# A change to a kernel

A Trainium2 kernel in Tile. Each change is traced through the code before it is run; then its result is given, and at the end why.

## The inputs

From the reference program:

~~~python
kernel_name = 'mk_macaron_d1_jaxref_r8_ac37a9'
_drawn_inputs = setup_inputs
def setup_inputs(seed: int=0):
    np.random.seed(seed)
    _w = jnp.asarray
    def _L0_attn_setup():
        import jax, jax.numpy as jnp
        import numpy as np
        D_MODEL = 128
        NUM_HEADS = 16
        D_K = D_MODEL // NUM_HEADS
        BATCH, SEQ = (2, 256)
        key = jax.random.key(seed)
        k = jax.random.split(key, 5)
        std = np.sqrt(2.0 / (D_MODEL + D_MODEL)).astype(np.float32)
        return {'x': jax.random.normal(k[0], (BATCH, SEQ, D_MODEL), dtype=jnp.float32), 'WQ': jax.random.normal(k[1], (D_MODEL, D_MODEL), dtype=jnp.float32) * std, 'WK': jax.random.normal(k[2], (D_MODEL, D_MODEL), dtype=jnp.float32) * std, 'WV': jax.random.normal(k[3], (D_MODEL, D_MODEL), dtype=jnp.float32) * std, 'WO': jax.random.normal(k[4], (D_MODEL, D_MODEL), dtype=jnp.float32) * std}
    _L0_attn_in = _L0_attn_setup()
    def _L0_ffn_setup():
        import jax, jax.numpy as jnp
        import numpy as np
        B, T, D, H, E, TOPK = (2, 256, 128, 256, 8, 2)
        key = jax.random.key(seed)
        ks = jax.random.split(key, 5)
        s_in = 1.0 / np.sqrt(D)
        s_hid = 1.0 / np.sqrt(H)
        return {'x': jax.random.normal(ks[0], (B, T, D), dtype=jnp.float32), 'gate_w': jax.random.normal(ks[1], (E, D), dtype=jnp.float32) * s_in, 'w1': jax.random.normal(ks[2], (E, H, D), dtype=jnp.float32) * s_in, 'w2': jax.random.normal(ks[3], (E, D, H), dtype=jnp.float32) * s_hid, 'w3': jax.random.normal(ks[4], (E, H, D), dtype=jnp.float32) * s_in}
    _L0_ffn_in = _L0_ffn_setup()
    _d = {'L0_attn_x': _L0_attn_in['x'], 'L0_attn_WQ': _L0_attn_in['WQ'], 'L0_attn_WK': _L0_attn_in['WK'], 'L0_attn_WV': _L0_attn_in['WV'], 'L0_attn_WO': _L0_attn_in['WO'], 'L0_ffn_gate_w': _L0_ffn_in['gate_w'], 'L0_ffn_w1': _L0_ffn_in['w1'], 'L0_ffn_w2': _L0_ffn_in['w2'], 'L0_ffn_w3': _L0_ffn_in['w3']}
    _x0 = _d['L0_attn_x']
    _d['L0_attn_x'] = jax.random.normal(jax.random.fold_in(jax.random.key(seed), 1), (16, 256, 128), dtype=_x0.dtype)
    del _x0
    return _d
def setup_inputs(seed=0):
    import zlib
    import numpy as np
    out = dict(_drawn_inputs(seed))
    spreads = {}
    factors = {}
    for name, (base, spread) in spreads.items():
        noise = np.random.default_rng([zlib.crc32(name.encode()), seed]).standard_normal(out[name].shape)
        drawn = base * np.exp(spread * noise) if base else spread * noise
        out[name] = jnp.asarray(drawn.astype(out[name].dtype))
    for name, factor in factors.items():
        out[name] = (out[name] * factor).astype(out[name].dtype)
    return out
~~~

## The kernel

This version passes the check below. Parts that the changes do not touch are left out, as marked.

~~~python
import itertools
from contextlib import ExitStack
from types import SimpleNamespace
import concourse.bass as bass
import concourse.tile as tile
from concourse import mybir
from concourse.bass import ts
from concourse.masks import make_identity
from concourse._compat import with_exitstack
FP = mybir.dt.float32
BF = mybir.dt.bfloat16
I32 = mybir.dt.int32
AF = mybir.ActivationFunctionType
ALU = mybir.AluOpType
AX = mybir.AxisListType
PSUM = bass.MemoryType.PSUM
P = 128
NB, SEQ, D = 16, 256, 128
NH, DK = 16, 8
NE, NHID = 8, 256
NHC = NHID // P
NG = NH // 4
SET = (0, 0, 0, 1)
FROM = ((0,) * 4, (DK,) * 4, (2 * DK,) * 4, (0, 0, DK, DK))
TOP = (24, 25, 26, 27)
BLK = 512
NBLK = NB * SEQ // BLK
TPB = BLK // P
NT = NB * SEQ // P
EPS = 1e-5
HT = NT // 2
JG = 3
NJG = 13
class InTurn:
    def __init__(self, *pools):
        self.pools = itertools.cycle(pools)
    def tile(self, *args, **kwargs):
        return next(self.pools).tile(*args, **kwargs)
class Part:
    def __init__(self, first, blocks, scratch):
        self.first, self.blocks = first, blocks
        self.ht = blocks * TPB
        self.nj = 2 * self.ht + NE - 1
        self.ng = -(-self.nj // JG)
        self.x, self.y = scratch
MASKED = -1e30
@with_exitstack
def macaron_kernel(
    ctx: ExitStack,
    tc: tile.TileContext,
    x: bass.AP,
    wq: bass.AP,
    wk: bass.AP,
    wv: bass.AP,
    wo: bass.AP,
    gate_w: bass.AP,
    w1: bass.AP,
    w3: bass.AP,
    w2: bass.AP,
    out: bass.AP,
):
    nc = tc.nc
    const = ctx.enter_context(tc.tile_pool(name="const", bufs=1))
    xpool = ctx.enter_context(tc.tile_pool(name="xpool", bufs=1))
    tpool = ctx.enter_context(tc.tile_pool(name="tpool", bufs=2))
    work = ctx.enter_context(tc.tile_pool(name="work", bufs=2))
    small = ctx.enter_context(tc.tile_pool(name="small", bufs=6))
    beginning = ExitStack()
    beginning.enter_context(
        tc.manual_schedule(
            engines={
                mybir.EngineType.PE,
                mybir.EngineType.Pool,
                mybir.EngineType.DVE,
                mybir.EngineType.Activation,
            }
        )
    )
    xs = []
    for t in range(NBLK):
        xs.append(xpool.tile([P, TPB, D], FP, tag=f"x{t}", name=f"x{t}"))
    def load_x(*blocks):
        for t in blocks:
            nc.sync.dma_start(
                out=xs[t], in_=x[ts(t, BLK), :].rearrange("(c p) d -> p c d", p=P)
            )
    def scratch(name, blocks):
        rows = Part(0, blocks, (None, None)).nj * P
        return tuple(tc.dram_tile([rows, D], FP, name=f"{name}_{s}") for s in "xy")
    places = [scratch(f"rows{i}", n) for i, n in enumerate((1, 3, 4))]
    ZW = 16
    zeros = const.tile([P, ZW * D], FP)
    nc.vector.memset(zeros, 0.0)
    def clear(i, queue=nc.sync):
        rows = places[i][0].rearrange("(p c) d -> p (c d)", p=P)
        n = rows.shape[1]
        for at in range(0, n, ZW * D):
            w = min(ZW * D, n - at)
            queue.dma_start(out=rows[:, at : at + w], in_=zeros[:, 0:w])
    gw_sb = const.tile([D, NE], FP)
    nc.scalar.dma_start(out=gw_sb, in_=gate_w)
    load_x(0, 1)
    clear(0)
    load_x(2, 3)
    w13_sb = const.tile([D, NE, 2, NHID], FP)
    w2_sb = const.tile([P, NHC, NE, D], FP)
    w13_f = w13_sb.rearrange("d e w h -> d (e w h)")
    w2_f = w2_sb.rearrange("p c e d -> p (c e d)")
    for n, w in enumerate((w1, w3)):
        nc.sync.dma_start(out=w13_sb[:, :, n, :], in_=w.rearrange("d (e h) -> d e h", h=NHID))
    nc.sync.dma_start(out=w2_sb, in_=w2)
    clear(1)
    load_x(4, 5, 6, 7)
    wq_in = const.tile([D, NG, 4, 32], FP)
    wk_in = const.tile([D, NG, 4, 32], FP)
    wv_sb = const.tile([D, D], FP)
    wo_sb = const.tile([D, D], FP)
    nc.sync.dma_start(out=wq_in.rearrange("d g i c -> d (g i c)"), in_=wq)
    nc.sync.dma_start(out=wk_in.rearrange("d g i c -> d (g i c)"), in_=wk)
    nc.sync.dma_start(out=wv_sb, in_=wv)
    nc.sync.dma_start(out=wo_sb, in_=wo)
    ident = const.tile([P, P], FP)
    make_identity(nc, ident)
    neg_half = const.tile([P, TPB], FP)
    nc.gpsimd.memset(neg_half, -0.5)
    rank = const.tile([P, HT, NE], FP)
    for e in range(NE):
        nc.gpsimd.memset(rank[:, :, e], float(NE - e))
    ones_b = const.tile([P, P], BF)
    nc.vector.memset(ones_b, 1.0)
    before_f = const.tile([P, P], FP)
    nc.gpsimd.memset(before_f, 1.0)
    nc.gpsimd.affine_select(
        out=before_f,
        in_=before_f,
# ... lines 136 to 141 left out
    before_b = const.tile([P, P], BF)
    nc.vector.tensor_scalar(before_b, before_f, -1.0, None, ALU.add)
    zero8 = const.tile([P, NE], FP)
    nc.vector.memset(zero8, 0.0)
    goes_on = {}
    for blocks in (1, 3, 4):
        n = blocks * TPB
        go = const.tile([P, NE, n], FP, tag=f"goes_on{n}", name=f"goes_on{n}")
        nc.gpsimd.memset(go.rearrange("p e t -> p (e t)"), 1.0)
        nc.gpsimd.memset(go[:, :, 0], 0.0)
        goes_on[n] = go.rearrange("p e t -> p (e t)")
    jgrid_i = const.tile([1, NJG * 4, NE], I32)
    nc.gpsimd.iota(
        jgrid_i, pattern=[[JG, NJG], [1, 4], [0, NE]], base=0, channel_multiplier=0
    )
    jgrid = const.tile([1, NJG * 4, NE], FP)
    nc.vector.tensor_copy(jgrid, jgrid_i)
    logits = const.tile([P, NT, NE], FP)
    placed, mpads, tops, vaugs = [], [], [], []
    def cleared(shape, tag):
        t = const.tile(shape, FP, tag=tag, name=tag)
        names = " ".join("abcd"[: len(shape) - 1])
        nc.scalar.copy(t.rearrange(f"p {names} -> p ({names})"), zeros[:, 0:1024])
        return t
    def value_columns(i):
        vaugs.append(cleared([P, 2, NH, 32], f"vaug{i}"))
    def value_ones(i):
        va = vaugs[i]
        va6 = va.rearrange("p k (j m i) c -> p (k j) m i c", j=2, m=2)
        for m in range(2):
            nc.gpsimd.memset(va6[:, :, m, :, 16 * m + DK], 1.0)
    for i in range(2):
        mpads.append(cleared([P, 2, NG, 4, 32], f"mpad{i}")[:, :, 0 : NG // 2])
        tops.append(const.tile([P, NG, 4, 3], FP, tag=f"top{i}", name=f"top{i}"))
    for i in range(2):
        value_columns(i)
    def moments(t):
        return finished(moments_in_steps(t))
    def finished(steps):
        while True:
            try:
                next(steps)
            except StopIteration as e:
                return e.value
    def moments_in_steps(t):
        xt = xs[t]
        st = small.tile([P, TPB, 6], FP, tag="bnst", name="st")
        mv = small.tile([P, TPB, 2], FP, tag="bnmv", name="mv")
# ... lines 190 to 194 left out
        ve = small.tile([P, TPB], FP, tag="ve", name="ve")
        nc.vector.tensor_scalar(ve, mv[:, :, 1], EPS, None, ALU.add)
        rstd = small.tile([P, TPB], FP, tag="rstd", name="rstd")
        nc.gpsimd.tensor_tensor(rstd, ve, neg_half, ALU.pow)
        return mv, rstd
    def normed_in_steps(t, mv, rstd):
        less = small.tile([P, TPB], FP, tag="less", name="less")
        nc.vector.scalar_tensor_tensor(less, mv[:, :, 0], -1.0, rstd, ALU.mult, ALU.mult)
        yield
        xn = xpool.tile([P, TPB, D], FP, tag=f"xn{t}", name=f"xn{t}")
# ... lines 205 to 215 left out
    def normed_by_scalar(t, mv, rstd, shared=False):
        less = small.tile([P, TPB], FP, tag="less", name="less")
        nc.vector.scalar_tensor_tensor(less, mv[:, :, 0], -1.0, rstd, ALU.mult, ALU.mult)
        xn = xpool.tile([P, TPB, D], FP, tag=f"xn{t}", name=f"xn{t}")
        for c in range(TPB):
            if shared and c >= TPB // 2:
                nc.vector.tensor_scalar(
# ... lines 223 to 226 left out
                    ALU.subtract,
                    ALU.mult,
                )
                continue
# ... lines 231 to 238 left out
    def norm_in_steps(t):
        mv, rstd = yield from moments_in_steps(t)
        yield
        return (yield from normed_in_steps(t, mv, rstd))
    def transposed(t, xn, ps, cuts=1):
        pt = ps.tile([P, BLK], FP, tag="misc", name="pt")
        for c in range(TPB):
            nc.tensor.transpose(pt[:, ts(c, P)], xn[:, c, :], ident)
        xnT = tpool.tile([D, BLK], FP, tag=f"xnT{t % 2}", name=f"xnT{t}")
        for h in range(cuts):
            w = BLK // cuts
            nc.scalar.copy(xnT[:, ts(h, w)], pt[:, ts(h, w)])
        return xnT
    untaken = {}
    def gate_logits(t, xnT, ps, late=False):
        pl = ps.tile([P, TPB, NE], FP, tag="misc", name="pl")
        for c in range(TPB):
            nc.tensor.matmul(
                out=pl[:, c, :], lhsT=xnT[:, ts(c, P)], rhs=gw_sb, start=True, stop=True
            )
        untaken[t] = pl
        if not late:
            take_logits(t)
    def take_logits(t):
        nc.vector.tensor_copy(logits[:, ts(t, TPB), :], untaken.pop(t))
    def route(part, ps):
        return finished(route_in_steps(part, ps))
    def route_in_steps(part, ps, fine=False, placed_at=None):
        ht = part.ht
        full = [P, ht, NE]
        lg = logits[:, part.first * TPB : part.first * TPB + ht, :]
        def new(name, shape=full, dt=FP, bufs=2):
            if ht in shape:
                at = shape.index(ht)
                big = work.tile(
                    shape[:at] + [HT] + shape[at + 1 :], dt, tag=f"g_{name}", name=name, bufs=bufs
                )
                return big[tuple([slice(None)] * at + [slice(0, ht)])]
            return work.tile(shape, dt, tag=f"g_{name}", name=name, bufs=bufs)
        def over(v):
            return v.unsqueeze(2).to_broadcast(full)
        def first_max(v, n):
            m = new(f"m{n}", [P, ht])
            nc.vector.tensor_reduce(m, v, AX.X, ALU.max)
            r = new(f"r{n}")
            nc.vector.tensor_tensor(r, v, over(m), ALU.is_equal)
            if fine:
                yield
            nc.vector.tensor_tensor(r, r, rank[:, 0:ht, :], ALU.mult)
            rm = new(f"rm{n}", [P, ht])
            nc.vector.tensor_reduce(rm, r, AX.X, ALU.max)
            hot = new(f"hot{n}")
# ... lines 291 to 293 left out
        yield
        rest = new("rest")
        nc.vector.scalar_tensor_tensor(rest, hot1, -3.0e38, lg, ALU.mult, ALU.add)
        m2, hot2 = yield from first_max(rest, 2)
        yield
        bf = work.tile([P, NE * HT], BF, tag="g_both", name="both")[:, 0 : NE * ht]
        both = bf.rearrange("p (e t) -> p t e", e=NE)
        nc.vector.tensor_tensor(both, hot1, hot2, ALU.add)
        d = new("d", [P, ht])
        nc.vector.tensor_tensor(d, m2, m1, ALU.subtract)
        yield
        pp = (ps or pools["side"]).tile([P, 2, NE * ht], FP, tag="misc", name="pc")
        for n, w in enumerate((ones_b, before_b)):
            nc.tensor.matmul(out=pp[:, n, :], lhsT=w, rhs=bf, start=True, stop=True)
        sums = work.tile([P, NE * HT], FP, tag="g_sums", name="sums")[:, 0 : NE * ht]
        nc.vector.tensor_tensor_scan(sums, goes_on[ht], pp[:, 0, :], 0.0, ALU.mult, ALU.add)
        ahead = work.tile([P, NE * HT], FP, tag="g_ahead", name="ahead")[:, 0 : NE * ht]
        nc.vector.tensor_tensor(ahead, sums, pp[:, 1, :], ALU.add)
        yield
        count = sums[:, ht - 1 :: ht]
        ci = new("ci", [P, NE], I32)
        nc.vector.tensor_scalar(ci, count, float(P - 1), None, ALU.add)
        nc.vector.tensor_scalar(ci, ci, 7, None, ALU.arith_shift_right)
        nt = new("nt", [P, NE])
        nc.vector.tensor_copy(nt, ci)
        upto = new("upto", [P, NE])
        nc.vector.tensor_tensor_scan(upto, nt, zero8, 0.0, ALU.add, ALU.add)
        base = new("base", [P, NE])
        nc.vector.tensor_tensor(base, upto, nt, ALU.subtract)
        yield
        ex = new("ex", [P, ht])
        nc.scalar.activation(ex, d, AF.Exp)
        row = new("row")
        nc.vector.scalar_tensor_tensor(
            row,
            base.unsqueeze(1).to_broadcast(full),
            float(P),
            ahead.rearrange("p (e t) -> p t e", e=NE),
            ALU.mult,
            ALU.add,
        )
        rows = new("rows", [P, 2, ht])
        pick = new("pick")
        for n, hot in enumerate((hot1, hot2)):
            if fine and n:
                yield
            nc.vector.tensor_tensor(pick, hot, row, ALU.mult)
            nc.vector.tensor_reduce(rows[:, n, :], pick, AX.X, ALU.add)
        rowi = new("rowi", [P, 2, ht], I32, bufs=3)
        nc.vector.tensor_copy(rowi, rows)
        if placed_at is not None:
            placed_at(rowi)
        yield
        grid = [1, part.ng * 4, NE]
        past = work.tile([1, NJG * 4, NE], FP, tag="g_past", name="past")[:, 0 : part.ng * 4, :]
        nc.vector.tensor_tensor(
            past,
            jgrid[:, 0 : part.ng * 4, :],
            upto[0:1, :].unsqueeze(1).to_broadcast(grid),
            ALU.is_ge,
        )
        if fine:
            yield
        ej = work.tile([1, NJG * 4], FP, tag="g_ej", name="ej")[:, 0 : part.ng * 4]
        nc.vector.tensor_reduce(ej, past, AX.X, ALU.add)
        eji = work.tile([1, NJG * 4], I32, tag="g_eji", name="eji", bufs=3)
        nc.vector.tensor_scalar(eji[:, 0 : part.ng * 4], ej, float(NE - 1), None, ALU.min)
        den = new("den", [P, ht])
        nc.vector.tensor_scalar(den, ex, 2.0, 2.0, ALU.mult, ALU.add)
        c = new("c", [P, 2, ht], bufs=3)
        nc.vector.reciprocal(c[:, 0, :], den)
        nc.vector.tensor_tensor(c[:, 1, :], ex, c[:, 0, :], ALU.mult)
        return rowi, eji, c
    def scatter(part, xns, rowi):
        key = f"scatter{groups[0]}"
        groups[0] += 1
        for t in range(part.ht):
            for n in range(2):
                i = nc.gpsimd.indirect_dma_start(
                    out=part.x,
                    out_offset=bass.IndirectOffsetOnAxis(ap=rowi[:, n, t : t + 1], axis=0),
                    in_=xns[part.first + t // TPB][:, t % TPB, :],
                    in_offset=None,
                )
                apart(i, key)
                yield
    groups = [0]
    def apart(i, key):
        tc.declare_no_dep(i.ins, group=key, reason="rows of their own")
        tc.add_to_no_dep_group(key, i.ins)
    def experts(part, eji):
        loaded, xTs, gs, es, ws = {}, {}, {}, {}, {}
        ys = {}
        def tiles(g):
            return min(JG, part.nj - g * JG)
        def load(g):
            xg = work.tile([P, JG, D], FP, tag="xg", name="xg", bufs=3)
            n = tiles(g)
            nc.sync.dma_start(
                out=xg[:, 0:n, :],
                in_=part.x[g * JG * P : (g * JG + n) * P, :].rearrange("(c p) d -> p c d", p=P),
            )
            loaded[g] = xg
        def turn(g):
            _, es[g] = nc.values_load_multi_w_load_instructions(
                eji[0:1, 4 * g : 4 * g + tiles(g)],
                engines=[mybir.EngineType.PE, mybir.EngineType.DVE],
                min_val=0,
                max_val=NE - 1,
                skip_runtime_bounds_check_because="the values are held within the experts",
            )
            px = made.banks.x.tile([P, JG, P], FP, tag="x", name="px")
            xg = loaded.pop(g)
            for c in range(tiles(g)):
                nc.tensor.transpose(px[:, c, :], xg[:, c, :], ident)
            xT = work.tile([D, JG, P], FP, tag="xgT", name="xgT", bufs=2)
            nc.scalar.copy(xT[:, 0 : tiles(g), :], px[:, 0 : tiles(g), :])
            xTs[g] = xT
        def weigh(j):
            g, c = divmod(j, JG)
            wt = work.tile([D, 2 * NHC, P], FP, tag="wt", name="wt", bufs=3)
            nc.vector.tensor_copy(
                wt.rearrange("d k h -> d (k h)"),
                w13_f[:, bass.ds(es[g][c] * (2 * NHID), 2 * NHID)],
            )
            ws[j] = wt
        def hidden(j):
            g, c = divmod(j, JG)
            ph = made.banks.h.tile([P, 2, NHC, P], FP, tag="h", name="ph")
            wt = ws.pop(j)
            for k in range(2 * NHC):
                nc.tensor.matmul(
                    out=ph[:, k // NHC, k % NHC, :],
                    lhsT=wt[:, k, :],
                    rhs=xTs[g][:, c, :],
                    start=True,
                    stop=True,
                )
            gt = work.tile([P, NHC, P], FP, tag="gt", name="gt", bufs=4)
            if made.by_tanh:
                nc.scalar.activation(gt, ph[:, 0], AF.Tanh, scale=0.5)
            else:
                nc.scalar.activation(gt, ph[:, 0], AF.Silu)
            gs[j] = gt
            return ph
        def gated(j, ph):
            gt = gs[j]
            if made.by_tanh:
                nc.vector.scalar_tensor_tensor(gt, gt, 1.0, ph[:, 0], ALU.add, ALU.mult)
                nc.vector.scalar_tensor_tensor(gt, gt, 0.5, ph[:, 1], ALU.mult, ALU.mult)
            else:
                nc.vector.tensor_tensor(gt, gt, ph[:, 1], ALU.mult)
        def project(j):
            g, c = divmod(j, JG)
            if c == 0:
                ys[g] = made.banks.y.tile([P, JG, D], FP, tag="y", name="py")
            gt = gs.pop(j)
            for hc in range(NHC):
                nc.tensor.matmul(
                    out=ys[g][:, c, :],
                    lhsT=gt[:, hc, :],
                    rhs=w2_f[:, bass.ds(es[g][c] * D + hc * (NE * D), D)],
                    start=(hc == 0),
                    stop=(hc == NHC - 1),
                )
            if c == tiles(g) - 1:
                n = c + 1
                yg = work.tile([P, JG, D], FP, tag="yg", name="yg", bufs=3)
                nc.scalar.copy(yg[:, 0:n, :], ys.pop(g)[:, 0:n, :])
                nc.scalar.dma_start(
                    out=part.y[g * JG * P : (g * JG + n) * P, :].rearrange(
                        "(c p) d -> p c d", p=P
                    ),
                    in_=yg[:, 0:n, :],
                )
        def fetch():
            load(0)
            load(1)
        def begin(banks):
            made.banks = banks
            turn(0)
            weigh(0)
            weigh(1)
            made.begun = True
        def run():
            for j in range(part.nj + 2):
                made.at = j
                ph = hidden(j) if j < part.nj else None
                if j < part.nj and j % JG == 0:
                    g = j // JG
                    if g + 2 < part.ng:
                        load(g + 2)
                    if g + 1 < part.ng:
                        turn(g + 1)
                if j + 2 < part.nj:
                    weigh(j + 2)
                if ph is not None:
                    gated(j, ph)
                if 0 <= j - 2:
                    project(j - 2)
                yield
        made = SimpleNamespace(part=part, fetch=fetch, begin=begin, tiles=run(), begun=False, by_tanh=False)
        return made
    def combine(part, rowi, c, after_block):
        late = []
        def add():
            t, n, yt = late.pop(0)
            b, k = divmod(t, TPB)
            xt = xs[part.first + b]
            nc.vector.scalar_tensor_tensor(
                xt[:, k, :], yt, c[:, n, t : t + 1], xt[:, k, :], ALU.mult, ALU.add
            )
            if k == TPB - 1 and n == 1:
                after_block(part.first + b)
        for t in range(part.ht):
            for n in range(2):
                yt = work.tile([P, D], FP, tag="yt", name="yt", bufs=8)
                nc.gpsimd.indirect_dma_start(
                    out=yt,
                    out_offset=None,
                    in_=part.y,
                    in_offset=bass.IndirectOffsetOnAxis(ap=rowi[:, n, t : t + 1], axis=0),
                )
                late.append((t, n, yt))
                if len(late) > 4:
                    add()
                yield
        while late:
            add()
    tick = const.tile([P, 1], FP)
    def every_other(transfers):
        for _ in transfers:
            yield
            yield
    def psum(stack, name, bufs, side=None):
        return stack.enter_context(tc.tile_pool(name=name, bufs=bufs, space=PSUM, side=side))
    def expert_banks(stack, one, hidden, side=None):
        return SimpleNamespace(
            x=psum(stack, "ps_x", one, side),
            h=psum(stack, "ps_h", hidden, side),
            y=psum(stack, "ps_y", one, side),
        )
    def manual():
        return tc.manual_schedule(
            engines={
                mybir.EngineType.PE,
                mybir.EngineType.Pool,
                mybir.EngineType.DVE,
                mybir.EngineType.Activation,
            }
        )
    pools = {}
    def experts_of(
# ... lines 547 to 552 left out
        then=None,
        opened=None,
        ahead=True,
    ):
        following = None
        def transfer():
            nc.gpsimd.memset(tick, 0.0)
            return next(beside, done)
        done = object()
        with opened or ExitStack() as stack:
            one = 1 if side[1] else 2
            if opened is None:
                banks = expert_banks(stack, one, 3 if side[1] else 4)
            else:
                banks = work.banks
                more = psum(stack, "ps_h2", 2)
                banks.h = InTurn(banks.h, more)
            if side[0]:
                pools["first"], pools["banks"] = psum(stack, "ps_f", 1), side[0]
            if side[1]:
                pools["side"] = psum(stack, "ps_m", side[1])
            stack.enter_context(manual())
            if not work.begun:
                work.fetch()
                work.begin(banks)
            work.banks = banks
            for _ in work.tiles:
                j = work.at
                for _ in range(pulls(j)):
                    next(aside, None)
                for _ in range(rate(j) if j >= 2 else 0):
                    transfer()
                if j == work.part.nj:
                    for _ in aside:
                        pass
                    while ahead and transfer() is not done:
                        pass
                    if then is not None:
                        following = then()
                        following.fetch()
                        following.begin(banks)
            while transfer() is not done:
                pass
        return following
    def attention(after):
        NP = NH // 2
        normed, ahead, xns, routes = {}, {}, {}, []
        qps, kps, qms = {}, {}, {}
        moves = []
        routing = [False]
        def ready(t):
            ahead[t] = yield from norm_in_steps(t)
            yield
        def project(b):
            if b % 2 == 0:
                normed[b // 2] = transposed(b // 2, ahead[b // 2], pools["side"])
                yield
            xT = normed[b // 2][:, ts(b % 2, SEQ)]
            qp = qps[b] = work.tile([P, NG, SEQ], FP, tag="qp", name="qp", bufs=3)
            kp = kps[b] = work.tile([P, 2, SEQ], FP, tag="kp", name="kp", bufs=3)
            def columns(i, pp):
                nc.tensor.matmul(out=pp, lhsT=placed[i], rhs=xT, start=True, stop=True)
            def both():
                pp = pools["side"].tile([P, SEQ], FP, tag="misc", name="ppb")
                columns(2, pp)
                nc.scalar.activation(qp[:, NG - 1, :], pp, AF.Copy, scale=q_own[:, NG - 1 : NG])
                for to, of in ((0, P // 2), (P // 2, 0)):
                    to, of = slice(to, to + P // 2), slice(of, of + P // 2)
                    nc.scalar.activation(
                        kp[to, 1, :], pp[of, :], AF.Identity, bias=k_bias[to, 1:2]
                    )
            pp = pools["side"].tile([P, SEQ], FP, tag="misc", name="ppq")
            columns(0, pp)
            for j in range(NG - 1):
                nc.scalar.activation(qp[:, j, :], pp, AF.Copy, scale=q_own[:, j : j + 1])
            yield
            pp = pools["side"].tile([P, SEQ], FP, tag="misc", name="ppk")
            columns(1, pp)
            nc.scalar.activation(kp[:, 0, :], pp, AF.Identity, bias=k_bias[:, 0:1])
            yield
            both()
            yield
            va = vaugs[b % 3]
            pv = pools["side"].tile([P, 2, D], FP, tag="misc", name="pv")
            for kt in range(2):
                nc.tensor.matmul(
                    out=pv[:, kt, :], lhsT=xT[:, ts(kt, P)], rhs=wv_sb, start=True, stop=True
                )
            va6 = va.rearrange("p k (j m i) c -> p (k j) m i c", j=2, m=2)
            pv6 = pv.rearrange("p k (j m i c) -> p (k j) m i c", j=2, m=2, i=4)
            for m in range(2):
                nc.scalar.copy(va6[:, :, m, :, 16 * m : 16 * m + DK], pv6[:, :, m, :, :])
            yield
        def first_scores(b, p, s):
            j, i0 = p // 2, 2 * (p % 2)
            qp, kp = qps[b], kps[b]
            for to, q, k in ((slice(0, 256), 1, slice(0, 256)), (slice(256, 384), 0, slice(0, 128))):
                for u in range(2):
                    r = slice(32 * (i0 + u), 32 * (i0 + u) + 32)
                    nc.tensor.matmul(
                        out=s[u][:, to],
                        lhsT=qp[r, j, ts(q, P)],
                        rhs=kp[r, SET[j], k],
                        start=(q == 1),
                        stop=False,
                    )
                yield
        def second_scores(b, p, s):
            j, i0 = p // 2, 2 * (p % 2)
            qm, kp = qms[b], kps[b]
            for to, k, q in ((slice(0, 128), 1, slice(128, 256)), (slice(128, 384), 0, slice(0, 256))):
                for u in range(2):
                    r = slice(32 * (i0 + u), 32 * (i0 + u) + 32)
                    nc.tensor.matmul(
                        out=s[:, u, to],
                        lhsT=kp[r, SET[j], ts(k, P)],
                        rhs=qm[r, j, q],
                        start=True,
                        stop=True,
                    )
                yield
        def maxima(b, p, s):
            j, i0 = p // 2, 2 * (p % 2)
            for u in range(2):
                nc.tensor.matmul(
                    out=s[u][:, 128:384], lhsT=ident_b, rhs=mask_qk, start=False, stop=True
                )
            for u in range(2):
# ... lines 681 to 686 left out
        def weights(s):
            pT = work.tile([P, 2, 384], FP, tag="pT", name="pT", bufs=5)
# ... lines 689 to 700 left out
        def scores(b, p):
            s2 = pools["second"].tile([P, 2, 512], FP, tag="w", name="sw") if b >= 0 else None
            s1 = None
            if b + 1 < NB:
                s1 = [pools["first"].tile([P, 512], FP, tag="m", name="sm", bufs=pools["banks"]) for _ in range(2)]
# ... lines 706 to 713 left out
        def gather_tops(b, jj):
            m, top = mpads[b % 2], tops[b % 2]
            def cols(q):
                return m[:, q, jj, :, TOP[2 * jj] : TOP[2 * jj] + 2].rearrange("p i j -> p j i")
            g = slice(2 * jj, 2 * jj + 2)
            nc.vector.tensor_tensor(cols(1), top[:, g, :, 0], top[:, g, :, 1], ALU.max)
            nc.vector.tensor_copy(cols(0), top[:, g, :, 2])
        def fold(b, jj):
            m = mpads[b % 2]
            if jj == 0:
                qms[b] = work.tile([P, NG, SEQ], FP, tag="qm", name="qm")
            pm = pools["side"].tile([P, SEQ], FP, tag="misc", name="pm")
            for q in range(2):
                nc.tensor.transpose(
                    pm[:, ts(q, P)], m[:, q, jj, :, :].rearrange("p i c -> p (i c)"), ident
                )
            for j in range(2 * jj, 2 * jj + 2):
                nc.vector.scalar_tensor_tensor(
# ... lines 732 to 734 left out
                    qps[b][:, j, :],
                    ALU.mult,
                    ALU.add,
                )
        def values(b, j, pTs, o):
            va = vaugs[b % 3]
            for kt, at, q in ((0, slice(128, 384), slice(0, 256)), (1, slice(0, 128), slice(128, 256))):
                for i in range(4):
                    nc.tensor.matmul(
                        out=o[32 * i : 32 * i + 32, j // 2, q],
                        lhsT=va[:, kt, 4 * j + i, :],
                        rhs=pTs[i // 2][:, i % 2, at],
                        start=(j % 2 == 0 and kt == 0),
                        stop=(j % 2 == 1 and kt == 1),
                    )
        def finish(b, o):
            oT = work.tile([P, 2, SEQ], FP, tag="oT", name="oT")
            nc.scalar.copy(oT, o)
            yield
            pq = pools["side"].tile([P, 2, 2, P], FP, tag="misc", name="pq")
            for q in range(2):
                for jj in range(2):
                    nc.tensor.transpose(pq[:, q, jj, :], oT[:, jj, ts(q, P)], ident)
            heads = pq.rearrange("p q j (i m c) -> p (q j) i m c", i=4, m=2)
            rc = small.tile([P, 4, 4, 2], FP, tag="rc", name="rc")
            nc.vector.reciprocal(rc, heads[:, :, :, :, DK])
            on = work.tile([P, 2, D], FP, tag="on", name="on")
            on6 = on.rearrange("p q (j m i c) -> p (q j) m i c", j=2, m=2, i=4)
            for m in range(2):
                nc.vector.tensor_tensor(
                    on6[:, :, m, :, :],
                    heads[:, :, :, m, 0:DK],
                    rc[:, :, :, m].unsqueeze(3).to_broadcast([P, 4, 4, DK]),
                    ALU.mult,
                )
            yield
            pt = pools["side"].tile([D, SEQ], FP, tag="misc", name="pt_o")
            for q in range(2):
                nc.tensor.transpose(pt[:, ts(q, P)], on[:, q, :], ident)
            onT = work.tile([D, SEQ], FP, tag="onT", name="onT")
            nc.scalar.copy(onT, pt)
            yield
            po = pools["side"].tile([P, 2, D], FP, tag="misc", name="po")
            for q in range(2):
                nc.tensor.matmul(
                    out=po[:, q, :], lhsT=onT[:, ts(q, P)], rhs=wo_sb, start=True, stop=True
                )
            xb = xs[b // 2][:, ts(b % 2, 2), :]
            nc.vector.tensor_tensor(xb, xb, po, ALU.add)
            if b % 2:
# ... lines 785 to 793 left out
                part = after[h]
                if t == part.first + part.blocks - 1:
                    routing[0] = True
                    yield
                    def move(rowi):
                        moves[0] = itertools.chain(moves[0], scatter(part, xns, rowi))
                    routes.append(
                        (yield from route_in_steps(part, None, True, move))
                    )
                    routing[0] = False
        coming_blocks = [None]
        def opening():
# ... lines 806 to 818 left out
        def steps(transfers, last_batch):
            moves.append(every_other(transfers))
            PROJECT = ((3, 5, 7), (1, 3))
            VALUES = ((4, 7), (4, 7))
            BLOCK = ((), (2, 3, 5, 6, 7))
            ENDED = ((2, 3, 4, 6, 7), (3, 6, 7))
            OLDER = ((), (1, 2, 3, 4, 5))
            ended, older, last = iter(()), iter(()), None
            coming = iter(())
            for b in range(NB):
# ... lines 829 to 835 left out
                for p in range(NP):
# ... lines 837 to 840 left out
                    if p == 0:
                        gather_tops(b, 1)
                        if last is not None:
                            values(b - 1, NG - 1, *last)
                            older = itertools.chain(older, ended)
                            ended = finish(b - 1, last[1])
# ... lines 847 to 857 left out
                    if p in ENDED[odd]:
                        next(ended, None)
                    if p in OLDER[odd] or routing[0] or b == NB - 1:
                        next(older, None)
                    if p in BLOCK[odd]:
# ... lines 863 to 865 left out
                    if p and p % 2 == 0:
                        if o is None:
                            o = pools["out"].tile([P, 2, SEQ], FP, tag="o", name="o")
                        values(b, p // 2 - 1, pTs[p - 2 : p], o)
                last = (pTs[NP - 2 :], o)
            values(NB - 1, NG - 1, *last)
            ending = finish(NB - 1, last[1])
            next(ending)
            return itertools.chain(older, ended, ending)
        return opening, steps, routes, moves
    ahead = [Part(0, 1, places[0]), Part(1, 3, places[1]), Part(4, 4, places[2])]
    after = [Part(0, 4, places[2]), Part(4, 3, places[1]), Part(7, 1, places[0])]
    stats, xns, xnTs, routes = {}, {}, {}, []
    def normed(t):
        xns[t] = normed_by_scalar(t, *stats[t])
    with tc.tile_pool(name="ps_first", bufs=8, space=PSUM) as ps:
        def turned(t, cuts=1):
            xnTs[t] = transposed(t, xns[t], ps, cuts)
        def gate(t):
            gate_logits(t, xnTs[t], ps, late=True)
        def some(steps, n):
            for _ in range(n):
                next(steps)
        stats[0] = moments(0)
        m1 = moments_in_steps(1)
        next(m1)
        xns[0] = normed_by_scalar(0, *stats[0], shared=True)
        stats[1] = finished(m1)
        turned(0, 2)
# ... lines 895 to 917 left out
        for _ in scatter(ahead[0], xns, routes[0][0]):
# ... lines 919 to 924 left out
        for n in range(6):
            next(second)
            nc.gpsimd.memset(tick, 0.0)
            if n % 2 and n < 4:
                t = ahead[2].first + n // 2
                stats[t] = moments(t)
    beginning.close()
    ident_b = const.tile([P, P], BF)
    mask_f = const.tile([P, P], FP)
    mask_two = const.tile([P, 2, P], BF)
    mask_qk = mask_two.rearrange("p i c -> p (i c)")
    own4 = const.tile([P, 4], FP)
    k_bias = const.tile([P, 2], FP)
    q_own = const.tile([P, NG], FP)
    top_own = const.tile([P, NG], FP)
    def constants():
        nc.vector.tensor_copy(ident_b, ident)
        nc.gpsimd.memset(mask_f, 0.0)
        nc.gpsimd.affine_select(
# ... lines 944 to 954 left out
        yield
        rows4 = ident.rearrange("p (i c) -> p i c", c=32)
        for j in range(NG):
            nc.vector.tensor_reduce(top_own[:, j : j + 1], ident[:, TOP[j] :: 32], AX.X, ALU.add)
        nc.vector.tensor_reduce(k_bias[:, 0:1], top_own[:, 0:3], AX.X, ALU.add, negate=True)
        nc.vector.tensor_reduce(k_bias[:, 1:2], top_own[:, 3:4], AX.X, ALU.add, negate=True)
        yield
        for j in range(NG):
# ... lines 963 to 969 left out
        w_sb = const.tile([D, 3, 4, 32], FP, tag="w_placed", name="w_placed")
        nc.gpsimd.memset(w_sb, 0.0)
        for n, w_in in enumerate((wq_in, wk_in)):
            for j in range(NG - 1):
                at = FROM[j][0]
                nc.gpsimd.tensor_copy(w_sb[:, n, :, at : at + DK], w_in[:, j, :, 0:DK])
            for h in range(2):
                at, to = FROM[NG - 1][2 * h], 2 * (h ^ n)
                nc.gpsimd.tensor_copy(
                    w_sb[:, 2, to : to + 2, at : at + DK],
                    w_in[:, NG - 1, 2 * h : 2 * h + 2, 0:DK],
                )
# ... lines 982 to 984 left out
    def others():
        part = ahead[2]
        blocks = range(part.first, part.first + part.blocks)
        for s in range(part.blocks + 2):
            t = part.first + s
            if t in blocks:
                normed(t)
            if t + 2 in blocks:
# ... lines 993 to 1001 left out
    def following(moves):
        while True:
            if next(moves[0], 0) is None:
                yield
            elif len(left_routes) == len(after):
                return
            else:
                yield
    def back(part, route, after_block):
        return combine(part, route[0], route[2], after_block)
    def store(t):
        nc.sync.dma_start(
            out=out[ts(t, BLK), :].rearrange("(c p) d -> p c d", p=P), in_=xs[t]
        )
    none = lambda t: None
    opening, steps, left_routes, left_moves = attention(after)
    tiles = experts(ahead[0], routes[0][1])
    tiles = experts_of(
        tiles,
        second,
        others(),
        (0, 2),
        rate=lambda j: 2,
        then=lambda: experts(ahead[1], routes[1][1]),
    )
    tiles = experts_of(
        tiles,
        scatter(ahead[2], xns, routes[2][0]),
        constants(),
        rate=lambda j: 2,
        then=lambda: experts(ahead[2], routes[2][1]),
# ... lines 1033 to 1048 left out
    def last_batch():
        if not behind:
            right.close()
            pools["side"] = one
            behind.append(experts(after[0], left_routes[0][1]))
            behind[0].by_tanh = True
            behind[0].fetch()
            return None
        behind[0].begin(expert_banks(opened, 1, 2, "right"))
        return lambda: next(behind[0].tiles)
# ... lines 1059 to 1062 left out
    tiles = experts_of(
        behind[0],
        following(left_moves),
        ending,
        (0, 2),
        rate=lambda j: 2,
# ... lines 1069 to 1071 left out
    tiles = experts_of(
        tiles,
        back(after[0], left_routes[0], store),
        then=lambda: experts(after[2], left_routes[2][1]),
        ahead=False,
    )
# ... lines 1078 to 1083 left out
    for _ in back(after[2], left_routes[2], store):
        pass
def kernel(**inputs):
# ... lines 1087 to 1089 left out
    def given(name):
        return np.asarray(inputs[f"L0_{name}"])
    def heads(w):
        padded = np.zeros((D, NH, 32), w.dtype)
        padded[:, :, :DK] = w.reshape(D, NH, DK)
        return padded.reshape(D, NH * 32)
# ... lines 1096 to 1108 left out
    for name, a in laid.items():
        a = np.ascontiguousarray(a)
        arrays[f"in_{name}"] = a
        args.append(
            nc.dram_tensor(f"in_{name}", a.shape, mybir.dt.from_np(a.dtype), kind="ExternalInput").ap()
        )
    args.append(nc.dram_tensor("out_y", (NB * SEQ, D), FP, kind="ExternalOutput").ap())
# ... lines 1116 to 1120 left out
~~~

## The check

Each version is built for the chip and then run in the instruction-level simulator with its race detector on. The run must end, and the outputs must be finite and agree with the reference within bounds. A version can fail by a data race, a semaphore race, a deadlock, NaN or inf, wrong values, a read of memory that it has not written, or a refusal by the build. The simulator fills memory that was never written with NaN and refuses most reads of bytes that still belong to an earlier tile. Tile gives a tile its slot at its first write; tiles of one tag take their slots in the order in which the code first writes them, while other ready work may be reordered; a deadlock over slots is found when the kernel is built.

## Change 1, to the kernel above

~~~diff
--- before.py
+++ after.py
@@ -31,6 +31,7 @@
 HT = NT // 2
 JG = 3
 NJG = 13
+SPARE = 3
 class InTurn:
     def __init__(self, *pools):
         self.pools = itertools.cycle(pools)
@@ -40,8 +41,10 @@
     def __init__(self, first, blocks, scratch):
         self.first, self.blocks = first, blocks
         self.ht = blocks * TPB
-        self.nj = 2 * self.ht + NE - 1
+        self.most = 2 * self.ht + NE - 1
+        self.nj = self.most - SPARE
         self.ng = -(-self.nj // JG)
+        self.grid = -(-self.most // JG)
         self.x, self.y = scratch
 MASKED = -1e30
 @with_exitstack
@@ -85,7 +88,7 @@
                 out=xs[t], in_=x[ts(t, BLK), :].rearrange("(c p) d -> p c d", p=P)
             )
     def scratch(name, blocks):
-        rows = Part(0, blocks, (None, None)).nj * P
+        rows = Part(0, blocks, (None, None)).most * P
         return tuple(tc.dram_tile([rows, D], FP, name=f"{name}_{s}") for s in "xy")
     places = [scratch(f"rows{i}", n) for i, n in enumerate((1, 3, 4))]
     ZW = 16
@@ -344,20 +347,22 @@
         if placed_at is not None:
             placed_at(rowi)
         yield
-        grid = [1, part.ng * 4, NE]
-        past = work.tile([1, NJG * 4, NE], FP, tag="g_past", name="past")[:, 0 : part.ng * 4, :]
+        n = part.grid * 4
+        grid = [1, n, NE]
+        past = work.tile([1, NJG * 4, NE], FP, tag="g_past", name="past")[:, 0:n, :]
         nc.vector.tensor_tensor(
             past,
-            jgrid[:, 0 : part.ng * 4, :],
+            jgrid[:, 0:n, :],
             upto[0:1, :].unsqueeze(1).to_broadcast(grid),
             ALU.is_ge,
         )
         if fine:
             yield
-        ej = work.tile([1, NJG * 4], FP, tag="g_ej", name="ej")[:, 0 : part.ng * 4]
+        ej = work.tile([1, NJG * 4], FP, tag="g_ej", name="ej")[:, 0:n]
         nc.vector.tensor_reduce(ej, past, AX.X, ALU.add)
-        eji = work.tile([1, NJG * 4], I32, tag="g_eji", name="eji", bufs=3)
-        nc.vector.tensor_scalar(eji[:, 0 : part.ng * 4], ej, float(NE - 1), None, ALU.min)
+        eji = work.tile([1, NJG * 4 + 1], I32, tag="g_eji", name="eji", bufs=3)
+        nc.vector.tensor_scalar(eji[:, 0:n], ej, float(NE - 1), None, ALU.min)
+        nc.vector.tensor_copy(eji[:, NJG * 4 : NJG * 4 + 1], upto[0:1, NE - 1 : NE])
         den = new("den", [P, ht])
         nc.vector.tensor_scalar(den, ex, 2.0, 2.0, ALU.mult, ALU.add)
         c = new("c", [P, 2, ht], bufs=3)
@@ -466,6 +471,60 @@
                     ),
                     in_=yg[:, 0:n, :],
                 )
+        def rest():
+            counted = nc.values_load(
+                eji[0:1, NJG * 4 : NJG * 4 + 1],
+                min_val=0,
+                max_val=part.most,
+                skip_runtime_bounds_check_because="tiles are counted by the routing",
+            )
+            banks = made.banks
+            with tc.If(counted > part.nj):
+                for j in range(part.nj, part.most):
+                    at = 4 * (j // JG) + j % JG
+                    _, (e,) = nc.values_load_multi_w_load_instructions(
+                        eji[0:1, at : at + 1],
+                        engines=[mybir.EngineType.PE, mybir.EngineType.DVE],
+                        min_val=0,
+                        max_val=NE - 1,
+                        skip_runtime_bounds_check_because="the values are held within the experts",
+                    )
+                    rows = slice(j * P, (j + 1) * P)
+                    xg = work.tile([P, JG, D], FP, tag="xg", name="xg", bufs=3)
+                    nc.sync.dma_start(out=xg[:, 0, :], in_=part.x[rows, :])
+                    px = banks.x.tile([P, JG, P], FP, tag="x", name="px")
+                    nc.tensor.transpose(px[:, 0, :], xg[:, 0, :], ident)
+                    xT = work.tile([D, JG, P], FP, tag="xgT", name="xgT", bufs=2)
+                    nc.scalar.copy(xT[:, 0, :], px[:, 0, :])
+                    wt = work.tile([D, 2 * NHC, P], FP, tag="wt", name="wt", bufs=3)
+                    nc.vector.tensor_copy(
+                        wt.rearrange("d k h -> d (k h)"),
+                        w13_f[:, bass.ds(e * (2 * NHID), 2 * NHID)],
+                    )
+                    ph = banks.h.tile([P, 2, NHC, P], FP, tag="h", name="ph")
+                    for k in range(2 * NHC):
+                        nc.tensor.matmul(
+                            out=ph[:, k // NHC, k % NHC, :],
+                            lhsT=wt[:, k, :],
+                            rhs=xT[:, 0, :],
+                            start=True,
+                            stop=True,
+                        )
+                    gt = work.tile([P, NHC, P], FP, tag="gt", name="gt", bufs=4)
+                    nc.scalar.activation(gt, ph[:, 0], AF.Silu)
+                    nc.vector.tensor_tensor(gt, gt, ph[:, 1], ALU.mult)
+                    py = banks.y.tile([P, JG, D], FP, tag="y", name="py")
+                    for hc in range(NHC):
+                        nc.tensor.matmul(
+                            out=py[:, 0, :],
+                            lhsT=gt[:, hc, :],
+                            rhs=w2_f[:, bass.ds(e * D + hc * (NE * D), D)],
+                            start=(hc == 0),
+                            stop=(hc == NHC - 1),
+                        )
+                    yg = work.tile([P, JG, D], FP, tag="yg", name="yg", bufs=3)
+                    nc.scalar.copy(yg[:, 0, :], py[:, 0, :])
+                    nc.scalar.dma_start(out=part.y[rows, :], in_=yg[:, 0, :])
         def fetch():
             load(0)
             load(1)
@@ -492,7 +551,9 @@
                 if 0 <= j - 2:
                     project(j - 2)
                 yield
-        made = SimpleNamespace(part=part, fetch=fetch, begin=begin, tiles=run(), begun=False, by_tanh=False)
+        made = SimpleNamespace(
+            part=part, fetch=fetch, begin=begin, tiles=run(), rest=rest, begun=False, by_tanh=False
+        )
         return made
     def combine(part, rowi, c, after_block):
         late = []
@@ -571,7 +632,8 @@
                 pools["first"], pools["banks"] = psum(stack, "ps_f", 1), side[0]
             if side[1]:
                 pools["side"] = psum(stack, "ps_m", side[1])
-            stack.enter_context(manual())
+            order = stack.enter_context(ExitStack())
+            order.enter_context(manual())
             if not work.begun:
                 work.fetch()
                 work.begin(banks)
@@ -591,6 +653,9 @@
                         following = then()
                         following.fetch()
                         following.begin(banks)
+            order.close()
+            work.rest()
+            order.enter_context(manual())
             while transfer() is not done:
                 pass
         return following
~~~

### Trace

1. Hunks, in the diff's order.
 - `SPARE = 3`: a constant.
 - `Part`: `most` is the old `nj`, `nj = most - SPARE`, `ng` follows the new `nj`, and `grid` follows `most`.
 - `scratch`: DRAM rows are sized by `most`.
 - Routing: `past`, `ej` and `eji` are cut to `part.grid * 4`. `eji` grows from 52 to 53 int32, and column 52 takes `upto[0:1, 7:8]`.
 - `rest()`: a count load and a `tc.If`. The body uses tags `xg`, `xgT`, `wt`, `gt`, `yg`, PSUM tags `x`, `h`, `y`, and DRAM `part.x`, `part.y`.
 - The namespace gains `rest`.
 - `experts_of`: the manual schedule sits in its own `ExitStack`, is closed before `work.rest()` and entered again afterwards.

2. Sizes.
 - One block: `ht`=4, `most`=15, `nj`=12, `ng`=4, `grid`=5.
 - Three blocks: `ht`=12, `most`=31, `nj`=28, `ng`=10, `grid`=11.
 - Four blocks: `ht`=16, `most`=39, `nj`=36, `ng`=12, `grid`=13.
 - The largest `grid*4` is 52, equal to `NJG * 4`, so the slices of `jgrid` and `past` fit and column 52 never overlaps the expert list. DRAM stays at 15, 31 and 39 tiles, as before.

3. Do the shortened static loops stay in range? For `nj`=28, g=9 has `tiles(9) = min(3, 28-27) = 1`. `load(9)` reads rows 27·128 to 28·128. `project(27)` has c=0, so it allocates `ys[9]` and meets `c == tiles(g) - 1` at once. For `nj`=12 the last trip is j=13 with `project(11)`, c=2, which stores group 3. `if j == work.part.nj` is still met, since j runs to nj+1. Prefetch stops at `g + 2 < part.ng`. These loops are consistent.

4. Is the count right and written before it is read? `ci = (count + 127) >> 7`, `nt` is its copy, and `upto` is its running sum over eight experts, so `upto[:, 7]` is the number of tiles in use. Its bound is 2·ht+7 = `most`, matching `max_val=part.most`. The copy is a [1,1] fp32 to int32 conversion on VectorE, SBUF to SBUF, from partition 0. It writes column 52 of the same `eji` tile that `rest()` loads, so the tracked write orders the load. Columns from `n` to 51 stay unwritten for small parts. The highest entry `rest` reads for `most`=31 is j=30, 4·10+0 = 40, below 44; for `most`=15 it is j=14, 4·4+2 = 18, below 20. No unwritten entry is read.

5. Can a needed tile go uncomputed? A row number is `base*128 + ahead`, below `upto[7]*128`. If `counted <= nj`, all gathered rows lie in static tiles. If `counted` is 13 with `nj`=12, the body computes tiles 12, 13 and 14. Tile 12 holds real rows. Tiles beyond the count have every `jgrid >= upto` true, so the expert is min(8, 7)=7 and the input is cleared or older finite rows. Those outputs are gathered by nobody. When the branch is not taken, the tail of `part.y` stays unwritten, but `combine` addresses rows only through `rowi`, so none of it is read.

6. Is the body's arithmetic the same? `hidden`/`gated` with `by_tanh` give (tanh(g/2)+1)·g·0.5·u, which is silu(g)·u. The body always uses `AF.Silu` and multiplies by `ph[:, 1]`, an equal value up to table accuracy. Weight index `e * 512`, four 128-column slices, and `e * D + hc * (NE * D)` all match the static code. Each `py[:, 0, :]` group opens with `start=(hc == 0)` and closes at hc=1 with no other group open in that bank. VectorE takes one PSUM input, `ph[:, 1]`, beside SBUF `gt`. Operands are legal.

7. Could the branch starve for slots, given that `following.begin(banks)` runs first? Held across the branch by the next part: `xg` for load(1), `xTs[0]` in tag `xgT`, and two `wt` tiles. Slots are xg 3, xgT 2, wt 3. That leaves at least one of each. Body trip 1 takes the last `wt`, the four matmuls read it, and trip 2 waits for that release, which lies inside the same body. The same holds for `xgT`, whose readers are those matmuls. Slots come from a free pool, so trip 2 need not take the slot of weigh(0). A strict ring would have locked here, but the allocator is not one.

8. PSUM slots. `px` of the next part's `turn(0)` is read by `nc.scalar.copy` before the branch, so even a one-buffer `ps_x` is free. `ys.pop(g)` was copied out by the last `project`; no `ph` is pending after the last `gated`. In the `opened` case `banks.h` is an `InTurn` whose `.tile` forwards the tag, and `made.banks` is that same object. All pools remain open because `work.rest()` is inside the `with`.

9. Does the data order hold around the branch? `part.x` rows were scattered before the part's `fetch`, since the scatter is drained ahead of `then`. Each `xg` load follows it through tracked DRAM access. The `part.y` writes in the body precede, in program order, the `back(...)` that gathers them. With `ahead=False`, `back(after[0])` straddles the branch of after[1], but reads places[2].y while the branch writes places[1].y. The no-dependency group covers only the scatters among themselves. The waits on conditional DMAs are generated by the framework, and nothing written by hand counts on them.

10. Python mechanics. An `ExitStack` may be entered again after `close()`, and the outer `stack` closes it at the end. `rest` finds `made` by closure, set before any call. Values of `es[0]` for the next part are loaded before the branch and used after it; the body loads a fresh `e`, so no register value made only inside the branch is needed outside.

11. Left-out lines. Part of `experts_of`, the calls for ahead[2] and after[2], and `opening` are partly unseen. A caller draining `tiles` without `experts_of` would skip `rest`; every printed finishing path goes through `experts_of`. The `eji` tile grows by 4 bytes, in three buffers; a total cannot be formed.

12. Weighing. No certain fault was found. The riskiest new access is the branch's use of `wt` and `xgT` while the next part holds slots; `bufs=3` and `bufs=2` against two and one held tiles, with releases inside each trip, closes it. The remaining doubt is a slot deadlock at build around the conditional block, or a builder objection to it. The forecast is that the version passes.

Verdict before the run: it passes the check (chance of passing: 70 in 100).

### Result

The version deadlocked.

~~~text
DeadlockException: Deadlock detected!
Tile xg_1056 (needed by I-1051, BassTileConditionalBlock from kernel.py::482) is waiting for a slot of tag 'xg' (without tag= or offset=, a tile's tag is its name) of pool 'work' (bufs=3); only 1 of that tag's slots is held (by xg_1016), but this control-flow block can't start until as many are free as its body uses.
If the tiles on a line above must be live at the same time, raise bufs= for their tag or give some of them another tag.
  line 1181, in kernel: with tile.TileContext(nc) as tc:
~~~

## Trying a fix

The message says that conditional block I-1051 needs slots of tag 'xg' (bufs=3) and waits because xg_1016 holds one. The body of rest() writes three xg tiles, since SPARE is 3, so the block needs all three slots before it starts. At j == part.nj, however, following.fetch() loads groups 0 and 1; begin() releases group 0 in turn(0), while group 1 waits for turn(1), which comes after work.rest(). Neither side can move. The change's work.rest() call set this off. begin() likewise leaves one xgT and two wt tiles live. One repair is to leave the body's tags free when the block starts. Running the next part's fetch and begin after rest() covers all three tags without more SBUF; a larger bufs for xg alone would leave the others.

~~~diff
--- before.py
+++ after.py
@@ -650,11 +650,11 @@
                     while ahead and transfer() is not done:
                         pass
-                    if then is not None:
-                        following = then()
-                        following.fetch()
-                        following.begin(banks)
             order.close()
             work.rest()
             order.enter_context(manual())
+            if then is not None:
+                following = then()
+                following.fetch()
+                following.begin(banks)
             while transfer() is not done:
                 pass
~~~

No xg, xgT or wt tile of the next part is written before the block, and first writes within a tag keep code order, so the SP load cannot overtake it. The scatter is still drained first where ahead is true, and the PSUM pools are still open. The next part's registers are now loaded after the branch. The remaining risk is a conditional-block fault that the deadlock hid, or a held tile in left-out lines; passing is more likely than not. Chance of passing: 70 in 100.

The patched version passed the check.

The pass bears out that the prefetched tiles blocked the conditional block; the patched version was not run on a chip. It cures the fault and keeps the shortened loops and the branch. It gives up issuing the next part's `fetch()` and `begin()` ahead of the last projection and the block. No run tested `wt` or `xgT` alone.

## Why change 1 failed

The deciding rule is in the message: a control-flow block waits until as many slots of a tag are free as its body uses. It comes from the way Tile schedules an `If`, everything inside as one unit that cannot interleave with outside instructions. So a release that comes only after the block cannot help it start. The kernel before the change printed no `tc.If` here, and in straight code a prefetched `xg` merely waited its turn.

On a chip. The build stops while the instructions are being ordered, so no program exists and nothing reaches a chip.

The trace in hindsight. Step 7 went wrong. It counted the holders correctly, then closed with "at least one of each" and "which lies inside the same body". It took it as enough that slots are handed out trip by trip within the block, as they are in straight code, and checked nothing about what a conditional block needs before it starts. The contrast drawn there with "A strict ring" missed the question: what mattered was the number of slots free before the block starts.

Step 8 asked the right question for the PSUM tags: whether anything outside holds their slots when the block starts. In the patched version the body still writes three `xgT` tiles over two slots, and it passed. A body may therefore write more tiles than a tag has slots, as long as its earlier tiles are released inside the body before its later ones need their slots, and nothing outside holds a slot that it needs.

The size and index counts of steps 2 to 4 stand. Step 12 repeated step 7's reason to call the risk closed, though it did leave a slot deadlock at build around the conditional block as its remaining doubt.

To carry over. When code that allocates tiles is put into a Tile `If` block, count the tiles of each tag over the whole body, up to at most `bufs`, and compare that with `bufs` less the slots held across the block, prefetched tiles of the next stage among them.
